# A change to a kernel

A Trainium2 kernel in raw Bass. Each change is traced through the code before it is run; then its result is given, and at the end why.

## The inputs

The reference program's inputs, by name, type and shape:

~~~text
L0_attn_a_x: float32 [32, 256, 128]
L0_attn_a_mu_x: float32 [128]
L0_attn_a_W_x1: float32 [128, 160]
L0_attn_a_W_x2: float32 [128, 5, 32]
L0_attn_a_x_bias: float32 [5, 128]
L0_attn_a_W_r: float32 [128, 64]
L0_attn_a_W_w1: float32 [128, 64]
L0_attn_a_W_w2: float32 [64, 64]
L0_attn_a_b_w2: float32 [64]
L0_attn_a_W_k: float32 [128, 64]
L0_attn_a_W_v: float32 [128, 128]
L0_attn_a_W_g: float32 [128, 128]
L0_attn_a_u: float32 [16, 4]
L0_attn_a_gn_w: float32 [128]
L0_attn_a_gn_b: float32 [128]
L0_attn_a_W_o: float32 [128, 128]
L0_attn_b_wq: float32 [128, 128]
L0_attn_b_bq: float32 [128]
L0_attn_b_wk: float32 [128, 128]
L0_attn_b_bk: float32 [128]
L0_attn_b_wv: float32 [128, 128]
L0_attn_b_bv: float32 [128]
L0_attn_b_wg: float32 [128, 128]
L0_attn_b_bg: float32 [128]
L0_attn_b_wo: float32 [128, 128]
L0_attn_b_bo: float32 [128]
L0_attn_b_wd: float32 [16, 128]
L0_attn_b_bd: float32 [16]
L0_attn_b_gamma: float32 [128]
L0_attn_b_beta: float32 [128]
L0_ffn_router_w: float32 [8, 128]
L0_ffn_w1: float32 [8, 128, 512]
L0_ffn_b1: float32 [8, 512]
L0_ffn_w2: float32 [8, 512, 128]
L0_ffn_b2: float32 [8, 128]
L1_attn_a_A: float32 [128, 128]
L1_attn_a_B_w: float32 [128, 128]
L1_attn_a_C_w: float32 [128, 128]
L1_attn_a_D: float32 [128]
L1_attn_b_Wr: float32 [1024, 128]
L1_attn_b_br: float32 [1024]
L1_attn_b_Wk: float32 [1024, 128]
L1_attn_b_bk: float32 [1024]
L1_attn_b_Wv: float32 [1024, 128]
L1_attn_b_bv: float32 [1024]
L1_attn_b_Wo: float32 [128, 1024]
L1_attn_b_bo: float32 [128]
L1_attn_b_time_decay: float32 [1024]
L1_attn_b_U: float32 [1024]
L1_ffn_w1: float32 [128, 512]
L1_ffn_b1: float32 [512]
L1_ffn_w2: float32 [512, 128]
L1_ffn_b2: float32 [128]
~~~

## The kernel

This version passes the check below. Parts that the changes do not touch are left out, as marked.

~~~python
import concourse.bass as bass
from concourse import mybir
from contextlib import ExitStack
import numpy as np
F32 = mybir.dt.float32
F16 = mybir.dt.float16
BF16 = mybir.dt.bfloat16
U32 = mybir.dt.uint32
ALU = mybir.AluOpType
ACT = mybir.ActivationFunctionType
AX = mybir.AxisListType
P = 128
D = 128
T = 256
# ... lines 15 to 17 left out
GT = 4
NG = TILES // GT
GW = GT * P
# ... lines 21 to 26 left out
    k.sb = lambda name, shape, dt=F32: ctx.enter_context(nc.sbuf_tensor(name, shape, dt))
    k.X = k.sb("X", [P, TILES, D])
    k.ident = k.sb("ident", [P, P])
# ... lines 30 to 36 left out
    k.xn = k.sb("xn", [P, 2, GT, D])
    k.mean_neg = k.sb("mean_neg", [P, TILES])
    k.rstd_all = k.sb("rstd_all", [P, TILES])
    k.shift_all = k.sb("shift_all", [P, TILES])
    return k
LN_TICKS = 2 * GT + 7
def layernorm_dve(k, s, dve, g, slot, xn_free, tile=None):
# ... lines 44 to 47 left out
        nc.vector.bn_stats(k.stats[:, i, :], k.X[:, tile(i), :]).then_inc(s["ln_tick"], 1)
    dve.wait_ge(s["ln_tick"], base + GT)
    mean_e, dev_e, mean_o, dev_o = (k.stats[:, :, j] for j in (1, 2, 4, 5))
    nc.vector.tensor_tensor(k.diff[:], mean_e, mean_o, ALU.subtract).then_inc(s["ln_tick"], 1)
    nc.vector.scalar_tensor_tensor(out=k.dev[:], in0=dev_e, scalar=D * LN_EPS, in1=dev_o, op0=ALU.add, op1=ALU.add).then_inc(s["ln_tick"], 1)
    nc.vector.tensor_tensor(k.mean[:], mean_e, mean_o, ALU.add).then_inc(s["ln_tick"], 1)
    dve.wait_ge(s["ln_tick"], base + GT + 1)
    nc.vector.scalar_tensor_tensor(out=k.diff[:], in0=k.diff[:], scalar=D / 4, in1=k.diff[:], op0=ALU.mult, op1=ALU.mult).then_inc(s["ln_tick"], 1)
    dve.wait_ge(s["ln_tick"], base + GT + 4)
    nc.vector.tensor_tensor(k.dev[:], k.dev[:], k.diff[:], ALU.add).then_inc(s["ln_tick"], 1)
    nc.vector.tensor_scalar(k.mean[:], k.mean[:], 0.5, None, ALU.mult).then_inc(s["ln_tick"], 1)
    dve.wait_ge(s["ln_tick"], base + GT + 5)
    nc.vector.tensor_scalar(k.vareps[:], k.dev[:], 1.0 / D, None, ALU.mult).then_inc(s["ln_tick"], 1)
# ... lines 61 to 66 left out
def layernorm_pool(k, s, pool, g):
    pool.wait_ge(s["ln_tick"], g * LN_TICKS + GT + 7)
    k.nc.gpsimd.tensor_tensor(k.rstd[:], k.vareps[:], k.neg_half[:], ALU.pow).then_inc(s["ln_rstd"], 1)
def at_least(eng, sem, v):
    if not (isinstance(v, int) and v <= 0):
        eng.wait_ge(sem, v)
def sems(nc, ctx, stage, names):
    named = {n: ctx.enter_context(nc.semaphore(stage + n)) for n in names.split()}
    def zero():
        with nc.Block() as block:
            @block.gpsimd
            def _(pool):
                runs = []
                for n in sorted(h.num for h in named.values()):
                    if runs and runs[-1].stop == n:
                        runs[-1] = range(runs[-1].start, n + 1)
                    else:
                        runs.append(range(n, n + 1))
                for run in runs:
                    nc.gpsimd.sem_clear(run)
    ctx.callback(zero)
    return named
def begin_loads(nc, arrive, loads):
    for dst, src in loads:
        nc.sync.dma_start(dst, src).then_inc(arrive, 16)
# ... lines 92 to 94 left out
        block = ctx.enter_context(nc.Block())
        xg = x.rearrange("b (h p) d -> p (b h) d", p=P)
        n = TILES // 4
        half = len(loads) // 2
        @block.sync
        def _(sp):
            nc.sync.dma_start(k.X[:, 0:n, :], xg[:, 0:n, :]).then_inc(s["x"], 16)
            for dst, src in loads[:half]:
                nc.sync.dma_start(dst, src).then_inc(s["w"], 16)
            for q in range(1, 4):
                nc.sync.dma_start(k.X[:, q * n:(q + 1) * n, :], xg[:, q * n:(q + 1) * n, :]).then_inc(x_in, 16)
            sp.wait_ge(s["w"], 16 * len(loads))
            sp.wait_ge(s["x"], 16)
        @block.scalar
        def _(act):
            for dst, src in loads[half:]:
                nc.scalar.dma_start(dst, src).then_inc(s["w"], 16)
        @block.gpsimd
        def _(pool):
            nc.gpsimd.memset(k.neg_half[:], -0.5)
            nc.gpsimd.memset(k.ident[:], 0.0).then_inc(s["zero"], 1)
            pool.wait_ge(s["zero"], 1)
            nc.gpsimd.affine_select(out=k.ident[:], in_=k.ident[:], compare_op=ALU.not_equal, fill=1.0,
                                    base=0, pattern=[[-1, P]], channel_multiplier=1).then_inc(s["ident"], 1)
            pool.wait_ge(s["ident"], 1)
def stage_ffn(nc, k, tag, w1, b1, w2, b2rep, out=None, arrive=None, loads=()):
    HID = w1.shape[1]
    NJ = HID // P
    with ExitStack() as ctx:
        s = sems(nc, ctx, tag, "ln_tick ln_rstd turned xT_ready up_done gelu_done down_done bias_done res_done stored")
        ps = lambda name, shape: ctx.enter_context(nc.psum_tensor(tag + name, shape, F32))
        turn = ps("turn", [P, 2, GW])
        hid = ps("hid", [P, NJ, GW])
        y = ps("y", [P, 2, GW])
        xT = ctx.enter_context(nc.sbuf_tensor(tag + "xT", [P, 2, GW], F32))
        hT = ctx.enter_context(nc.sbuf_tensor(tag + "hT", [P, NJ, GW], F32))
        block = ctx.enter_context(nc.Block())
# ... lines 132 to 135 left out
            def _(sp):
                for a, b in PARTS:
                    sp.wait_ge(s["res_done"], b)
                    nc.sync.dma_start(og[:, a * GT:b * GT, :], k.X[:, a * GT:b * GT, :]).then_inc(s["stored"], 16)
                sp.wait_ge(s["stored"], 16 * len(PARTS))
        if loads:
            @block.sync
            def _(sp):
                begin_loads(nc, arrive, loads)
                sp.wait_ge(arrive, 16 * len(loads))
        @block.vector
        def _(dve):
            def ln(g, slot, wait):
                def xn_free():
                    if wait:
                        dve.wait_ge(s["turned"], g - 1)
                layernorm_dve(k, s, dve, g, slot, xn_free)
            def residual(g, slot):
                dve.wait_ge(s["down_done"], g + 1)
                dve.wait_ge(s["bias_done"], g + 1)
                xg = k.X[:, bass.ds(g * GT, GT), :].rearrange("p a b -> p (a b)")
                nc.vector.tensor_tensor(xg, y[:, slot, :], xg, ALU.add).then_inc(s["res_done"], 1)
# ... lines 158 to 165 left out
        def _(pool):
            layernorm_pool(k, s, pool, 0)
            layernorm_pool(k, s, pool, 1)
            def one(g):
                if g + 2 < NG:
                    layernorm_pool(k, s, pool, g + 2)
                pool.wait_ge(s["ln_tick"], (g + 1) * LN_TICKS)
                xg = k.X[:, bass.ds(g * GT, GT), :]
                nc.gpsimd.tensor_tensor(xg, xg, b2rep[:, None, :].to_broadcast([P, GT, D]), ALU.add).then_inc(s["bias_done"], 1)
            for g in range(0, NG):
                one(g)
        @block.tensor
        def _(pe):
# ... lines 179 to 185 left out
            def up(g, slot, wait):
                pe.wait_ge(s["xT_ready"], g + 1)
                for j in range(NJ):
                    if wait:
                        pe.wait_ge(s["gelu_done"], (g - 1) * NJ + j + 1)
                    nc.tensor.matmul(hid[:, j, :], lhsT=w1[:, j * P:(j + 1) * P], rhs=xT[:, slot, :],
                                     start=True, stop=True).then_inc(s["up_done"], 1)
            def down(g, slot, wait):
                if wait:
                    pe.wait_ge(s["res_done"], g - 1)
                for j in range(NJ):
                    pe.wait_ge(s["gelu_done"], g * NJ + j + 1)
                    for i in range(GT):
                        m = nc.tensor.matmul(y[:, slot, i * P:(i + 1) * P], lhsT=hT[:, j, i * P:(i + 1) * P],
                                             rhs=w2[:, j, :], start=(j == 0 and i == 0), stop=(j == NJ - 1),
                                             skip_group_check=True)
                m.then_inc(s["down_done"], 1)
# ... lines 203 to 209 left out
        def _(act):
# ... lines 211 to 215 left out
            def gelu(g, slot, wait):
                for j in range(NJ):
                    act.wait_ge(s["up_done"], g * NJ + j + 1)
                    if wait and j == 0:
                        act.wait_ge(s["down_done"], g)
                    nc.scalar.activation(hT[:, j, :], hid[:, j, :], ACT.Gelu, bias=b1[:, j:j + 1]).then_inc(s["gelu_done"], 1)
# ... lines 222 to 231 left out
def stage_rwkv(nc, k, tag, w, x_in, arrive, loads):
    with ExitStack() as ctx:
# ... lines 234 to 237 left out
        ps = lambda name, shape: ctx.enter_context(nc.psum_tensor(tag + name, shape, F32))
        sb = lambda name, shape, dt=F32: ctx.enter_context(nc.sbuf_tensor(tag + name, shape, dt))
        vp = ps("vp", [P, 2, GW])
        bank = ps("bank", [P, 5, GW])
        oc = ps("oc", [P, GT, P])
        xT = sb("xT", [P, 2, 2, T + 1])
# ... lines 244 to 254 left out
        S = sb("S", [P, VQ, 2, T + 1])
# ... lines 256 to 284 left out
        at = {name: bank[:, b, :] for name, b in BANK.items()}
# ... lines 286 to 288 left out
        block = ctx.enter_context(nc.Block())
        @block.sync
        def _(sp):
            begin_loads(nc, arrive, loads)
            sp.wait_ge(arrive, 16 * len(loads))
        @block.vector
        def _(dve):
# ... lines 296 to 310 left out
                nc.vector.tensor_tensor(k.diff[:], mean_e, mean_o, ALU.subtract).then_inc(s["ln_tick"], 1)
                nc.vector.scalar_tensor_tensor(out=k.dev[:], in0=dev_e, scalar=D * LN_EPS, in1=dev_o, op0=ALU.add, op1=ALU.add)\
                    .then_inc(s["ln_tick"], 1)
                nc.vector.tensor_tensor(mean[:, u, :], mean_e, mean_o, ALU.add).then_inc(s["ln_tick"], 1)
# ... lines 315 to 318 left out
                nc.vector.tensor_tensor(k.dev[:], k.dev[:], k.diff[:], ALU.add).then_inc(s["ln_tick"], 1)
                nc.vector.tensor_scalar(mean[:, u, :], mean[:, u, :], -0.5, None, ALU.mult).then_inc(s["ln_tick"], 1)
                dve.wait_ge(s["ln_tick"], base + GT + 5)
                nc.vector.tensor_scalar(vareps[:, u, :], k.dev[:], 1.0 / D, None, ALU.mult).then_inc(s["ln_tick"], 1)
# ... lines 323 to 386 left out
            def residual(p):
                dve.wait_ge(s["y_done"], p + 1)
                xg = k.X[:, p * GT:(p + 1) * GT, :].rearrange("p a b -> p (a b)")
                nc.vector.tensor_tensor(xg, at["y"], xg, ALU.add).then_inc(s["res_done"], 1)
# ... lines 391 to 434 left out
                nc.gpsimd.tensor_tensor(rstd[:, u, :], vareps[:, u, :], k.neg_half[:], ALU.pow).then_inc(s["ln_rstd"], 1)
# ... lines 436 to 469 left out
        def _(pe):
# ... lines 471 to 495 left out
                    mm = nc.tensor.transpose(at["turn"][:, i * P:(i + 1) * P], k.xn[:, p % 2, i, :], k.ident[:])
# ... lines 497 to 540 left out
            def out(p):
                pe.wait_ge(s["z_done"], p + 1)
                pe.wait_ge(s["nt_out"], p + 1)
                for i in range(GT):
                    mm = nc.tensor.matmul(at["y"][:, i * P:(i + 1) * P], lhsT=z[:, i * P:(i + 1) * P], rhs=w["a_wo"][:],
                                          start=True, stop=True, skip_group_check=True)
                mm.then_inc(s["y_done"], 1)
            def heads(p):
# ... lines 549 to 556 left out
                for i in range(GT):
                    mm = nc.tensor.matmul(oc[:, i, :], lhsT=cv[:, i * P:(i + 1) * P], rhs=w["a_cent"][:], start=False, stop=True,
                                          skip_group_check=True)
# ... lines 560 to 594 left out
        def _(act):
# ... lines 596 to 640 left out
            def layernorm(p):
# ... lines 642 to 644 left out
                for i in range(GT):
                    mm = nc.scalar.activation(k.xn[:, u, i, :], k.X[:, p * GT + i, :], ACT.Identity, scale=rstd[:, u, i:i + 1],
                                              bias=shift[:, u, i:i + 1])
# ... lines 648 to 696 left out
def retention_project(nc, k, tag, w, scr, VO, XM):
    with ExitStack() as ctx:
# ... lines 699 to 701 left out
        ps = lambda name, shape: ctx.enter_context(nc.psum_tensor(tag + name, shape, F32))
        sb = lambda name, shape, dt=F32: ctx.enter_context(nc.sbuf_tensor(tag + name, shape, dt))
        turn = ps("turn", [P, 2, GW])
# ... lines 705 to 707 left out
        xT = sb("xT", [P, 2, GW])
# ... lines 709 to 718 left out
        block = ctx.enter_context(nc.Block())
# ... lines 720 to 746 left out
        def _(pool):
            for g in range(NG):
                for j in range(2):
                    pool.wait_ge(s["cs_done"], 4 * g + 2 * j + 2)
                    at_least(pool, s["lo_done"], 2 * g - 1 + j)
                    nc.gpsimd.tensor_tensor(rot[:, j, :], cs[:, 2 * j, :], cs[:, 2 * j + 1, :], ALU.add).then_inc(s["rot_done"], 1)
        @block.scalar
        def _(act):
# ... lines 755 to 759 left out
            def normalise(g, slot):
                at_least(act, s["turned"], g - 1)
                for i in range(GT):
                    n = g * GT + i
                    mm = nc.scalar.activation(k.xn[:, slot, i, :], k.X[:, n, :], ACT.Identity, scale=k.rstd_all[:, n:n + 1],
                                              bias=k.shift_all[:, n:n + 1])
# ... lines 766 to 830 left out
def retention_decay(nc, k, tag, w, scr, XM, LD, Qm):
    with ExitStack() as ctx:
        s = sems(nc, ctx, tag, "pre mm th e ld ldd back parts r_out biased")
        BL = B * HB // P
        ps = ctx.enter_context(nc.psum_tensor(tag + "ps", [HB, B], F32))
        sb = lambda name, shape, dt=F32: ctx.enter_context(nc.sbuf_tensor(tag + name, shape, dt))
# ... lines 837 to 843 left out
        block = ctx.enter_context(nc.Block())
        @block.gpsimd
        def _(pool):
            nc.gpsimd.memset(Qm[:], 0.0)
        @block.tensor
        def _(pe):
            nc.tensor.matmul(ps[:], lhsT=w["c_wd"][:], rhs=XM[:], start=True, stop=True).then_inc(s["mm"], 1)
        @block.scalar
        def _(act):
            act.wait_ge(s["pre"], 2)
            act.wait_ge(s["mm"], 1)
            nc.scalar.activation(t[:], ps[:], ACT.Tanh, scale=0.5 / T, bias=hb[:, 0:1]).then_inc(s["th"], 1)
            act.wait_ge(s["th"], 1)
            nc.scalar.activation(t[:], t[:], ACT.Exp, scale=-4 * LN2, bias=ec[:, 0:1]).then_inc(s["e"], 1)
            act.wait_ge(s["e"], 1)
            nc.scalar.preload_act_table_set("natural_log_exp_and_others")
            nc.scalar.activation(t[:], t[:], ACT.Ln, scale=-1.0, bias=1.0).then_inc(s["ld"], 1)
# ... lines 861 to 874 left out
        def _(dve):
            nc.vector.memset(ec[:], -9 * LN2).then_inc(s["pre"], 1)
            nc.vector.tensor_scalar(hb[:], w["c_bd"][:], 0.5, None, ALU.mult).then_inc(s["pre"], 1)
            for g in range(NG):
                xg = k.X[:, g * GT:(g + 1) * GT, :]
# ... lines 880 to 890 left out
def retention_attend(nc, k, tag, w, scr, VO, LD, Qm, mv):
    with ExitStack() as ctx:
# ... lines 893 to 897 left out
        ps = lambda name, shape: ctx.enter_context(nc.psum_tensor(tag + name, shape, F32))
        sb = lambda name, shape, dt=F32: ctx.enter_context(nc.sbuf_tensor(tag + name, shape, dt))
# ... lines 900 to 907 left out
        E = sb("E", [P, 8, 4, P])
# ... lines 909 to 916 left out
        block = ctx.enter_context(nc.Block())
# ... lines 918 to 1089 left out
        def _(act):
# ... lines 1091 to 1099 left out
            def place(b):
                act.wait_ge(s["o_done"], b + 1)
                act.wait_ge(s["vs_done"], b + 1)
                nc.scalar.copy(VO[:, bass.ds(b * 2, 2), :], misc[:, 1:3, :]).then_inc(s["vo_done"], 1)
# ... lines 1104 to 1130 left out
        def _(pool):
# ... lines 1132 to 1136 left out
            def iteration(i, u, last=False):
                b = i * NB + u
                for h in range(HB):
# ... lines 1140 to 1143 left out
                    diag = E[:, h % 8, 0:4:3, :]
# ... lines 1145 to 1153 left out
def retention_finish(nc, k, tag, w, scr, VO, mv):
    with ExitStack() as ctx:
# ... lines 1156 to 1158 left out
        ps = lambda name, shape: ctx.enter_context(nc.psum_tensor(tag + name, shape, F32))
        sb = lambda name, shape, dt=F32: ctx.enter_context(nc.sbuf_tensor(tag + name, shape, dt))
# ... lines 1161 to 1173 left out
        block = ctx.enter_context(nc.Block())
        @block.sync
        def _(sp):
            for g in range(NG):
                at_least(sp, s["z_done"], g - NS + 1)
                nc.sync.dma_start(gate[:, g % NS, :], scr["gate"][:, g * GW:(g + 1) * GW]).then_inc(gin[g % NS], 16)
# ... lines 1180 to 1192 left out
        def _(dve):
# ... lines 1194 to 1213 left out
            def residual(g):
                dve.wait_ge(s["y_done"], g + 1)
                xg = k.X[:, g * GT:(g + 1) * GT, :].rearrange("p a b -> p (a b)")
                nc.vector.tensor_tensor(xg, y[:, g % 2, :], xg, ALU.add).then_inc(s["res_done"], 1)
# ... lines 1218 to 1224 left out
        def _(pool):
            nc.gpsimd.memset(nh[:], -0.5).then_inc(s["nh"], 1)
            pool.wait_ge(s["nh"], 1)
            pool.wait_ge(s["ve"], 1)
            nc.gpsimd.tensor_tensor(rs[:], ve[:], nh[:], ALU.pow).then_inc(s["rst"], 1)
        @block.scalar
        def _(act):
            act.wait_ge(s["ab"], 4)
            for g in range(NG):
                at_least(act, s["z_done"], g - 1)
                for b in range(2):
                    at = 2 * g + b
                    mm = nc.scalar.activation(za[:, g % 2, b * T:(b + 1) * T], VO[:, 2 * at:2 * at + 2, :].rearrange("p a q -> p (a q)"),
                                              ACT.Identity, scale=a[:, at:at + 1], bias=sh[:, at:at + 1])
                mm.then_inc(s["za_done"], 1)
# ... lines 1240 to 1243 left out
def stage_wkv(nc, k, tag, w):
# ... lines 1245 to 1251 left out
    UN = 2 * NCC * 2
    N = NG * UN
    with ExitStack() as ctx:
# ... lines 1255 to 1258 left out
        ps = lambda name, shape: ctx.enter_context(nc.psum_tensor(tag + name, shape, F32))
        sb = lambda name, shape, dt=F32: ctx.enter_context(nc.sbuf_tensor(tag + name, shape, dt))
# ... lines 1261 to 1266 left out
        xT = sb("xT", [P, 2, T + 1])
# ... lines 1268 to 1276 left out
        at_ = sb("at", [P, 4, GW])
# ... lines 1278 to 1293 left out
        block = ctx.enter_context(nc.Block())
# ... lines 1295 to 1298 left out
        place = lambda m: ((m % UN) // 4, m % 2, (m % UN) // 2 % 2)
        carries = lambda g, m: g * (UN // 2) + m // 4 * 2 + m % 2 + 1
        @block.sync
        def _(sp):
            sp.wait_ge(s["pre_v"], 6)
            for dst, row in ((ubk[:], 1), (decay[0:3, :], 0), (decay[3:6, :], 2), (brr[:], 3), (bvr[:], 4)):
                nc.sync.dma_start(dst, terms[row:row + 1, :, :]).then_inc(s["pre_dma"], 16)
            sp.wait_ge(s["pre_dma"], 80)
        @block.vector
        def _(dve):
# ... lines 1309 to 1329 left out
            def ln(g, slot, wait, between=None):
                def xn_free():
                    if between:
                        between()
                    if wait:
                        dve.wait_ge(s["turned"], g - 1)
                layernorm_dve(k, s, dve, g, slot, xn_free)
# ... lines 1337 to 1387 left out
            def residual(g):
                dve.wait_ge(s["y_done"], (g + 1) * UN)
                dve.wait_ge(s["bias_done"], g + 1)
                xg = k.X[:, bass.ds(g * GT, GT), :]
                nc.vector.tensor_tensor(xg, y[:], xg, ALU.add).then_inc(s["res_done"], 1)
# ... lines 1393 to 1403 left out
            def group(g, u, first):
# ... lines 1405 to 1429 left out
        def _(pool):
# ... lines 1431 to 1448 left out
            def group(g, first):
                for m in range(UN):
# ... lines 1451 to 1453 left out
                    if m == 3:
                        pool.wait_ge(s["ln_tick"], (g + 1) * LN_TICKS)
                        xg = k.X[:, bass.ds(g * GT, GT), :]
# ... lines 1457 to 1465 left out
        def _(pe):
            pe.wait_ge(s["pre_v"], 10)
            pe.wait_ge(s["pre_dma"], 80)
            for wn, cc, delta in FOLDS:
                nc.tensor.matmul(delta, lhsT=mean[:], rhs=w[wn][:, cc * GW:(cc + 1) * GW], start=True, stop=False,
                                 skip_group_check=True)
                nc.tensor.matmul(delta, lhsT=share[:], rhs=ROWS[wn][:, cc * GW:(cc + 1) * GW], start=False, stop=True,
                                 skip_group_check=True).then_inc(s["delta_done"], 1)
# ... lines 1474 to 1516 left out
            def out(n, m, free):
                b, cc, h = place(m)
                pe.wait_ge(s["gt_done"], n + 1)
                if m == 0:
                    at_least(pe, s["res_done"], free)
                for c in range(GT):
                    mm = nc.tensor.matmul(y[:, b * 2 + h, :], lhsT=gts[:, m % 2, c, :], rhs=wos[:, cc * GT + c, :],
                                          start=(m == 0 and c == 0), stop=(cc == NCC - 1 and c == GT - 1), skip_group_check=True)
                mm.then_inc(s["y_done"], 1)
# ... lines 1526 to 1565 left out
        def _(act):
# ... lines 1567 to 1600 left out
            def back(n, m):
                act.wait_ge(s["tr_done"], n + 1)
                at_least(act, s["y_done"], n - 1)
                turned = gt[:].rearrange("p (c t) -> p c t", c=GT)
# ... lines 1605 to 1638 left out
NE = 8
CAP = 2 * T // NE + 1
ROUNDS = -(-CAP // 8)
NJH = 4
QB = 4
# ... lines 1644 to 1647 left out
QW = QB * CAP
RB = P // NE
def stage_route(nc, k, tag, w, xn_d, val_d, idx_d):
    with ExitStack() as ctx:
        s = sems(nc, ctx, tag, "ln_tick ln_rstd xn_done turned xT_ready logits stored0 stored1 soft exp_done rows work top0 top1 out")
        ps = lambda name, shape: ctx.enter_context(nc.psum_tensor(tag + name, shape, F32))
        sb = lambda name, shape, dt=F32: ctx.enter_context(nc.sbuf_tensor(tag + name, shape, dt))
        turn = ps("turn", [P, 2, GW])
        lg = ps("lg", [P, TILES, NE])
        rows = ps("rows", [P, 2, T])
        xT = sb("xT", [P, 2, GW])
# ... lines 1659 to 1673 left out
        block = ctx.enter_context(nc.Block())
        @block.sync
        def _(sp):
# ... lines 1677 to 1688 left out
            sp.wait_ge(s["out"], 64)
        @block.vector
        def _(dve):
            def moments(g, u):
                at_least(dve, s["ln_tick"], g * MOMENTS)
                at_least(dve, s["xn_done"], (g - 1) * GT)
                for i in range(GT):
                    nc.vector.bn_stats(k.stats[:, i, :], k.X[:, g * GT + i, :]).then_inc(s["ln_tick"], 1)
                dve.wait_ge(s["ln_tick"], g * MOMENTS + GT)
                mean_e, dev_e, mean_o, dev_o = (k.stats[:, :, j] for j in (1, 2, 4, 5))
                nc.vector.tensor_tensor(k.diff[:], mean_e, mean_o, ALU.subtract).then_inc(s["ln_tick"], 1)
                nc.vector.scalar_tensor_tensor(out=k.dev[:], in0=dev_e, scalar=D * LN_EPS, in1=dev_o, op0=ALU.add, op1=ALU.add)\
                    .then_inc(s["ln_tick"], 1)
                nc.vector.tensor_tensor(mean[:, u, :], mean_e, mean_o, ALU.add).then_inc(s["ln_tick"], 1)
# ... lines 1703 to 1706 left out
                nc.vector.tensor_tensor(k.dev[:], k.dev[:], k.diff[:], ALU.add).then_inc(s["ln_tick"], 1)
                nc.vector.tensor_scalar(mean[:, u, :], mean[:, u, :], 0.5, None, ALU.mult).then_inc(s["ln_tick"], 1)
                dve.wait_ge(s["ln_tick"], g * MOMENTS + GT + 5)
                nc.vector.tensor_scalar(vareps[:, u, :], k.dev[:], 1.0 / D, None, ALU.mult).then_inc(s["ln_tick"], 1)
            def normalise(g, u, wait):
                if wait:
                    dve.wait_ge(s["turned"], g - 1)
                    dve.wait_ge(stored[u], (g - u) * 8)
                dve.wait_ge(s["ln_rstd"], g + 1)
                for i in range(GT):
                    nc.vector.tensor_scalar(k.xn[:, u, i, :], k.X[:, g * GT + i, :], mean[:, u, i:i + 1], rstd[:, u, i:i + 1],
                                            ALU.subtract, ALU.mult).then_inc(s["xn_done"], 1)
# ... lines 1719 to 1730 left out
            nc.vector.tensor_reduce(mx[:], lg[:], AX.X, ALU.max).then_inc(s["soft"], 1)
# ... lines 1732 to 1734 left out
            nc.vector.tensor_reduce(sm[:], ex[:], AX.X, ALU.add).then_inc(s["soft"], 1)
# ... lines 1736 to 1761 left out
        def _(pool):
            for i in range(0, NG // 2):
                for u in range(2):
                    g = i * 2 + u
                    pool.wait_ge(s["ln_tick"], (g + 1) * MOMENTS)
                    nc.gpsimd.tensor_tensor(rstd[:, u, :], vareps[:, u, :], k.neg_half[:], ALU.pow).then_inc(s["ln_rstd"], 1)
        @block.tensor
        def _(pe):
            def turn_in(g, slot, wait):
                pe.wait_ge(s["xn_done"], (g + 1) * GT)
                if wait:
                    pe.wait_ge(s["xT_ready"], g - 1)
                for i in range(GT):
                    mm = nc.tensor.transpose(turn[:, slot, i * P:(i + 1) * P], k.xn[:, slot, i, :], k.ident[:])
                mm.then_inc(s["turned"], 1)
            def logits(g, slot):
                pe.wait_ge(s["xT_ready"], g + 1)
# ... lines 1779 to 1798 left out
        def _(act):
            def evac(g, slot, wait):
                act.wait_ge(s["turned"], g + 1)
                if wait:
                    act.wait_ge(s["logits"], g - 1)
                nc.scalar.copy(xT[:, slot, :], turn[:, slot, :]).then_inc(s["xT_ready"], 1)
# ... lines 1805 to 1811 left out
def stage_experts(nc, k, tag, w, xn_d, val_d, idx_d, arrive, loads):
    with ExitStack() as ctx:
        s = sems(nc, ctx, tag, "const slots cols_ps cols high low stage0 stage1 onehot misc misc_free up_done gelu_done "
                 "down_done y_done sel_done ahead root root_done shift_done")
        ps = lambda name, shape: ctx.enter_context(nc.psum_tensor(tag + name, shape, F32))
        sb = lambda name, shape, dt=F32: ctx.enter_context(nc.sbuf_tensor(tag + name, shape, dt))
        misc = ps("misc", [P, 4, 512])
        hid = ps("hid", [P, 2, 512])
# ... lines 1820 to 1822 left out
        both = sb("both", [B, 2, SL])
# ... lines 1824 to 1829 left out
        xg = sb("xg", [P, 2, NE, QB, CAP])
        hT = sb("hT", [P, 2, NJH, QW])
# ... lines 1832 to 1842 left out
        block = ctx.enter_context(nc.Block())
# ... lines 1844 to 1849 left out
        def _(sp):
            def load(q, slot, wait):
                if wait == 2:
                    sp.wait_ge(s["misc"], 8)
                if wait > 2:
                    sp.wait_ge(s["misc"], first_unit(q - 3) + 8)
# ... lines 1856 to 1869 left out
            sp.wait_ge(s["slots"], 32)
            for u in range(2):
                sp.wait_ge(stage[u], 32 * (NQ // 2))
            sp.wait_ge(arrive, 16 * len(loads))
        @block.gpsimd
        def _(pool):
# ... lines 1876 to 1881 left out
            def inverse(q):
                at = slice(q * W2, (q + 1) * W2)
                pool.wait_ge(s["ahead"], AHEAD * (q + 1))
                nc.gpsimd.tensor_tensor(k.rstd_all[:, at], vareps[:], neg_half[:], ALU.pow).then_inc(s["root_done"], 1)
                pool.wait_ge(s["root_done"], q + 1)
                nc.gpsimd.tensor_tensor(k.shift_all[:, at], k.mean_neg[:, at], k.rstd_all[:, at], ALU.mult).then_inc(s["shift_done"], 1)
# ... lines 1888 to 1898 left out
        def _(dve):
# ... lines 1900 to 1913 left out
            def y_out(q, e):
                dve.wait_ge(s["down_done"], q * NE + e + 1)
                nc.vector.tensor_scalar(yT[:, :, e, :], yp[:, e % 2, 0:QW].rearrange("p (b c) -> p b c", b=QB),
                                        w["m_b2"][:, e:e + 1], None, ALU.add).then_inc(s["y_done"], 1)
# ... lines 1918 to 1932 left out
            def bn(q, i0, i1):
# ... lines 1934 to 1937 left out
                for i in range(i0, i1):
                    nc.vector.bn_stats(st[:, i, :], k.X[:, q * W2 + i, :]).then_inc(s["ahead"], 1)
# ... lines 1940 to 1991 left out
        def _(pe):
# ... lines 1993 to 2005 left out
            def up(q, slot, e, j, later):
                c = e * NJH + j
                if e == 0 and j == 0:
                    pe.wait_ge(s["misc_free"], first_unit(q - 1) + 8 if later else 8)
                if later or c >= 2:
                    pe.wait_ge(s["gelu_done"], q * NE * NJH + c - 1)
                nc.tensor.matmul(hid[:, c % 2, 0:QW], lhsT=w["m_w1"][:, e, j * P:(j + 1) * P],
                                 rhs=xg[:, slot, e, :, :].rearrange("p b c -> p (b c)"), start=True, stop=True)\
                    .then_inc(s["up_done"], 1)
            def down(q, e, j, later):
                pe.wait_ge(s["gelu_done"], q * NE * NJH + e * NJH + j + 1)
                if j == 0 and (later or e >= 2):
                    pe.wait_ge(s["y_done"], q * NE + e - 1)
                mm = nc.tensor.matmul(yp[:, e % 2, 0:QW], lhsT=w["m_w2"][:, e, j, :], rhs=hT[:, e % 2, j, :],
                                      start=(j == 0), stop=(j == NJH - 1))
                if j == NJH - 1:
                    mm.then_inc(s["down_done"], 1)
            def quad(q, u, first, last):
# ... lines 2024 to 2033 left out
                pe.wait_ge(s["y_done"], (q + 1) * NE)
# ... lines 2035 to 2069 left out
        def _(act):
            def high_part(q, slot):
                act.wait_ge(stage[slot], 16 * (q - slot) + 32)
                nc.scalar.copy(xh[:, slot], xs[:, slot]).then_inc(s["high"], 1)
            def quad(q, u, first, last):
                for e in range(NE):
                    if e == 1 and not last:
                        high_part(q + 2, u)
                    for j in range(NJH):
                        c = e * NJH + j
                        act.wait_ge(s["up_done"], q * NE * NJH + c + 1)
                        if j == 0 and (not first or e >= 2):
                            act.wait_ge(s["down_done"], q * NE + e - 1)
                        nc.scalar.activation(hT[:, e % 2, j, :], hid[:, c % 2, 0:QW], ACT.Gelu,
                                             bias=w["m_b1"][:, c:c + 1]).then_inc(s["gelu_done"], 1)
            high_part(0, 0)
            high_part(1, 1)
            quad(0, 0, True, False)
            quad(1, 1, False, False)
            for i in range(1, NQ // 2 - 1):
                for u in range(2):
                    quad(i * 2 + u, u, False, False)
            quad(NQ - 2, 0, False, True)
            quad(NQ - 1, 1, False, True)
# ... lines 2094 to 2145 stand in the diff
                pe.wait_ge(s["xn_done"], n * GT + 2 * half + 2)
                at_least(pe, s["xT_ready"], 2 * (n - 1))
                for i in (2 * half, 2 * half + 1):
                    m = nc.tensor.transpose(turn[:, n % 2, half, i % 2, :], k.xn[:, n % 2, i, :], k.ident[:])
                m.then_inc(s["turned"], 1)
            def seed(c, piece):
                if c % HALF == 0 and piece == 0:
                    pe.wait_ge(s["xT_ready"], 2 * HALF * (c // HALF + 1))
                t = c * CK + piece * SC
                m = nc.tensor.matmul(rec[:, c % 2, piece * SC * B:(piece + 1) * SC * B], lhsT=w["r_b"][:],
                                     rhs=xT[:, :, t:t + SC].rearrange("p b t -> p t b"), start=(piece == 0), stop=False,
                                     skip_group_check=True)
                if piece == SEEDS - 1:
                    m.then_inc(s["seeded"], 1)
            def step(c, t):
                n = c * CK + t
                if n:
                    pe.wait_ge(s["h_done"], n)
                else:
                    pe.wait_ge(s["zero"], 1)
                prev = ring[:, c % 2, t - 1, :] if t else ring[:, 1 - c % 2, CK - 1, :]
                nc.tensor.matmul(rec[:, c % 2, t * B:(t + 1) * B], lhsT=w["r_a"][:], rhs=prev, start=False, stop=True,
                                 skip_group_check=True).then_inc(s["p_done"], 1)
            def out(n, i):
# ... lines 2170 to 2199 stand in the diff
                b, h = place(n)
                act.wait_ge(s["turned"], 2 * n + half + 1)
                nc.scalar.copy(xT[:, b + 2 * half:b + 2 * half + 2, h * P:(h + 1) * P], turn[:, n % 2, half, 0:2, :])\
                    .then_inc(s["xT_ready"], 1)
            def step(c, t):
                n = c * CK + t
                if t == 0:
# ... lines 2207 to 2220 stand in the diff
    rows = lambda w: c(w.reshape(-1, P, w.shape[-1]).transpose(1, 0, 2))
    o = {"x": a["L0_attn_a_x"]}
    o["f_w1"] = a["L1_ffn_w1"]
    o["f_b1"] = col(a["L1_ffn_b1"])
    o["f_w2"] = rows(a["L1_ffn_w2"])
    o["f_b2"] = c(np.broadcast_to(a["L1_ffn_b2"], (P, D)))
    for n, src in (("wr", "Wr"), ("wk", "Wk"), ("wv", "Wv")):
        o["b_" + n] = c(a["L1_attn_b_" + src].T)
    o["b_wo"] = rows(c(a["L1_attn_b_Wo"].T))
    td, u, br, bk, bv = (a["L1_attn_b_" + n] for n in ("time_decay", "U", "br", "bk", "bv"))
    o["b_vec"] = c(np.stack([td, u, u, br, bv]))
    o["b_add"] = c(np.stack([np.zeros_like(bk), bk, np.zeros_like(bk), np.zeros_like(bk), np.zeros_like(bk)]))
    o["b_sgn"] = np.array([[-1.0], [1.0], [-1.0], [1.0], [1.0]], np.float32)
    at = np.arange(P)
    o["b_tri"] = ((at[:, None] < at[None, :]) | (at[None, :] == 0)).astype(np.float32)
    o["b_mask"] = np.stack([at > 0, at >= 0], axis=1).astype(np.float32)
    time = np.stack([at, np.where(at == 0, T - 1, P - 1 + at)])
    o["b_left"] = c(np.stack([T - 1 - time] * 3 + [np.ones_like(time)] * 3).astype(np.float32))
    o["b_bo"] = c(np.broadcast_to(a["L1_attn_b_bo"], (P, D)))
    o["m_router"] = c(a["L0_ffn_router_w"].T)
    o["m_w1"] = c(a["L0_ffn_w1"].transpose(1, 0, 2))
    o["m_b1"] = col(a["L0_ffn_b1"].reshape(-1))
    o["m_w2"] = c(a["L0_ffn_w2"].reshape(NE, NJH, P, D).transpose(2, 0, 1, 3))
    o["m_b2"] = c(a["L0_ffn_b2"].T)
# ... lines 2245 to 2251 stand in the diff
    wx2 = np.zeros((P, 5, D), np.float32)
    for i in range(5):
        at = LR * min(i, 3)
        wx2[at:at + LR, i, :] = a["L0_attn_a_W_x2"][:, i, :].T
    o["a_wx2"] = wx2
    o["a_xb"] = c(a["L0_attn_a_x_bias"].T)
    o["a_ww1"] = a["L0_attn_a_W_w1"]
    twice = lambda v: c(np.concatenate([v, v], axis=1))
    o["a_ww2"] = twice(a["L0_attn_a_W_w2"])
    o["a_bw2"] = c(np.tile(a["L0_attn_a_b_w2"], 2).reshape(P, 1))
    o["a_wr"] = twice(a["L0_attn_a_W_r"])
    o["a_wk"] = twice(a["L0_attn_a_W_k"])
    wv = a["L0_attn_a_W_v"].reshape(D, HA, 2, VQ).transpose(0, 3, 2, 1)
    o["a_wv"] = c(np.repeat(wv[..., None], KD, axis=4).reshape(D, VQ, P))
    o["a_wvv"] = a["L0_attn_a_W_v"]
    o["a_wg"] = a["L0_attn_a_W_g"]
    o["a_u"] = c(np.tile(a["L0_attn_a_u"].reshape(-1), 2).reshape(P, 1))
    o["a_gnw"] = col(a["L0_attn_a_gn_w"])
    o["a_gnb"] = col(a["L0_attn_a_gn_b"])
    o["a_wo"] = a["L0_attn_a_W_o"]
    cent = np.eye(P) - np.kron(np.eye(HA), np.full((VD, VD), 1.0 / VD))
    o["a_cent"] = cent.astype(np.float32)
    rows = cent.reshape(HA, 2, VQ, P).transpose(1, 0, 2, 3)
    o["a_sel"] = np.repeat(rows[:, :, None], KD, axis=2).reshape(P, VQ, P).astype(np.float32)
    o["a_csel"] = np.repeat(np.kron(np.eye(HA), np.ones((1, VD))), KD, axis=0).astype(np.float32)
    p = np.arange(P)
# ... lines 2278 to 2281 left out
    o["c_wqk"] = c(np.stack([q[feat].T, q[swap].T, kk[feat].T, kk[swap].T], axis=1))
    o["c_bqk"] = c(np.stack([bq[feat], bq[swap], bk[feat], bk[swap]], axis=1))
    inv = 1.0 / 10000.0 ** (np.arange(0, HD, 2) / HD)
# ... lines 2285 to 2301 left out
def stage_weights(nc, k, ctx, tag, args, prefix):
    tiles, loads = {}, []
    for name, ap in args.items():
# ... lines 2305 to 2309 left out
        t = ctx.enter_context(nc.sbuf_tensor(tag + name, list(ap.shape), F32))
        tiles[name] = t
        loads.append((t[:], ap))
    return tiles, loads
def hybrid_program(nc, args, out):
    with ExitStack() as top:
        k = open_core(nc, top)
        wf, loads_f = stage_weights(nc, k, top, "w", args, "f_")
# ... lines 2318 to 2320 left out
        scr = retention_scratch(nc)
        arrived = sems(nc, top, "in_", "x m c r b")
        wr, loads_r = stage_weights(nc, k, top, "w", args, "r_")
        x_in = arrived["x"]
        with ExitStack() as moe:
            wm, loads_m = stage_weights(nc, k, moe, "w", args, "m_")
            with ExitStack() as ctx:
                wa, loads_a = stage_weights(nc, k, ctx, "w", args, "a_")
                stage_load(nc, k, args["x"], x_in, loads_a)
                stage_rwkv(nc, k, "a_", wa, x_in, arrived["m"], loads_m)
            with ExitStack() as ctx:
                wc, loads_c = stage_weights(nc, k, ctx, "w", args, "c_")
                stage_moe(nc, k, "m0_", wm, xn_d, val_d, idx_d, arrived["c"], loads_c)
# ... lines 2334 to 2342 stand in the diff
    import concourse.bacc as _bacc
    from concourse import mybir as _mybir
    from concourse.bass_utils import run_bass_kernel_spmd as _run
    nc = _bacc.Bacc("TRN2", target_bir_lowering=False, num_devices=1)
    arrays, args = {}, {}
    for name, a in lay_out({n: np.asarray(v) for n, v in inputs.items()}).items():
        a = np.ascontiguousarray(a)
        arrays["in_" + name] = a
        args[name] = nc.dram_tensor("in_" + name, a.shape, _mybir.dt.from_np(a.dtype), kind="ExternalInput").ap()
    out = nc.dram_tensor("out_x", (B, T, D), F32, kind="ExternalOutput").ap()
    hybrid_program(nc, args, out)
    r = _run(nc, [arrays], core_ids=[0])
    return r.results[0]["out_x"]
~~~

## The check

Each version is built for the chip and then run in the instruction-level simulator with its race detector on. The run must end, and the outputs must be finite and agree with the reference within bounds. A version can fail by a data race, a semaphore race, a deadlock, NaN or inf, wrong values, a read of memory that it has not written, or a refusal by the build. The simulator fills memory that was never written with NaN and refuses most reads of bytes that still belong to an earlier tile. The race detector takes semaphore waits and drains, with what follows from them, as order. Queue order serves between TensorE's matmuls and transposes, except in the row-tile case below; on another engine it does not order a compute instruction's write after an earlier compute instruction's read, whatever the distance. It also counts as data races, when nothing orders them, two engines on one PSUM bank and 32-partition quadrant, reads included; two matmuls from different row tiles of one tiling mode into one bank and quadrant; and two Pool instructions in which different Q7 cores both read or both write the same 16 partitions, the cores being counted from each operand's start partition. A wait on an engine's compute instruction covers its earlier compute instructions. Most reads of SBUF or PSUM bytes last written under another tensor's name are refused, padding included.

## Change 1, to the kernel above

~~~diff
--- before.py
+++ after.py
@@ -2094,52 +2094,111 @@
 def stage_moe(nc, k, tag, w, xn_d, val_d, idx_d, arrive, loads):
     stage_route(nc, k, tag + "r_", w, xn_d, val_d, idx_d)
     stage_experts(nc, k, tag + "x_", w, xn_d, val_d, idx_d, arrive, loads)
-def stage_rnn(nc, k, tag, w):
+def stage_rnn_ffn(nc, k, tag, w, w1, b1, w2, b2rep, arrive, loads):
     CK = GW // B
     NC = T // CK
     HALF = NG // 2
+    HID = w1.shape[1]
+    NJ = HID // P
+    UN = 2 * NJ
+    HW = GW // 2
     with ExitStack() as ctx:
-        s = sems(nc, ctx, tag, "xn_done diag zero turned xT_ready seeded p_done h_done kept y_done res_done")
+        s = sems(nc, ctx, tag, "xn_done zero turned xT_ready seeded p_done h_done kept scaled direct y_done res_done "
+                 "ln_tick ln_rstd fturned fx_ready up_done gelu_done down_done bias_done fres_done")
         ps = lambda name, shape: ctx.enter_context(nc.psum_tensor(tag + name, shape, F32))
         sb = lambda name, shape: ctx.enter_context(nc.sbuf_tensor(tag + name, shape, F32))
         turn = ps("turn", [P, 2, 2, GT, P])
         rec = ps("rec", [P, 2, GW])
-        y = ps("y", [P, 2, GT, D])
+        fy = ps("fy", [P, 2, GW])
+        hid = turn[:, 0].rearrange("p a b c -> p a (b c)")
+        fturn = turn[:, 1, 0]
+        y = turn[:, 1, 1]
         xT = sb("xT", [P, B, T])
         H = sb("H", [P, B, T])
         ring = sb("ring", [P, 2, CK, B])
-        diag = sb("diag", [P, P])
+        xd = sb("xd", [P, 2, GT, D])
+        fxT = sb("fxT", [P, 2, GW])
+        hT = sb("hT", [P, 2, NJ, GW])
         SEEDS = 4
         SC = CK // SEEDS
+        C0 = HALF
+        OUT_AT = (5, 6, 7, 8)
+        TURN_AT = 10
+        END = C0 + NG + 3
         block = ctx.enter_context(nc.Block())
         place = lambda n: (n % HALF * GT, n // HALF)
+        group = lambda n: k.X[:, 2 * place(n)[0] + place(n)[1]:2 * (place(n)[0] + GT - 1) + place(n)[1] + 1:2, :]
+        @block.sync
+        def _(sp):
+            begin_loads(nc, arrive, loads)
+            sp.wait_ge(arrive, 16 * len(loads))
         @block.vector
         def _(dve):
-            nc.vector.tensor_scalar(diag[:], k.ident[:], w["r_d"][:, 0:1], None, ALU.mult).then_inc(s["diag"], 1)
-            def ln(n):
+            def ln(n, m):
                 b, h = place(n)
-                at_least(dve, s["turned"], 2 * (n - 1))
+                at_least(dve, s["turned"], 2 * min(m - 1, NG))
+                at_least(dve, s["scaled"], m - 1 - HALF)
                 for i in range(GT):
                     tile = 2 * (b + i) + h
-                    nc.vector.tensor_scalar(k.xn[:, n % 2, i, :], k.X[:, tile, :], k.rstd_all[:, tile:tile + 1],
+                    nc.vector.tensor_scalar(k.xn[:, m % 2, i, :], k.X[:, tile, :], k.rstd_all[:, tile:tile + 1],
                                             k.shift_all[:, tile:tile + 1], ALU.mult, ALU.add).then_inc(s["xn_done"], 1)
             def residual(n):
+                dve.wait_ge(s["y_done"], n + 1)
+                dve.wait_ge(s["direct"], (n + HALF) % NG + 1)
+                nc.vector.tensor_tensor(group(n), y, group(n), ALU.add).then_inc(s["res_done"], 1)
+            def ffn_ln(n):
                 b, h = place(n)
-                dve.wait_ge(s["y_done"], n + 1)
-                xg = k.X[:, 2 * b + h:2 * (b + GT - 1) + h + 1:2, :]
-                nc.vector.tensor_tensor(xg, y[:, n % 2], xg, ALU.add).then_inc(s["res_done"], 1)
+                def xn_free():
+                    at_least(dve, s["fturned"], n - 1)
+                    if n < 2:
+                        dve.wait_ge(s["scaled"], NG)
+                dve.wait_ge(s["res_done"], n + 1)
+                layernorm_dve(k, s, dve, n, n % 2, xn_free, lambda i: 2 * (b + i) + h)
+            def ffn_residual(n):
+                dve.wait_ge(s["down_done"], n + 1)
+                dve.wait_ge(s["bias_done"], n + 1)
+                nc.vector.tensor_tensor(group(n), fy[:, n % 2, :].rearrange("p (a d) -> p a d", a=GT), group(n), ALU.add)\
+                    .then_inc(s["fres_done"], 1)
             for n in range(NG):
-                ln(n)
-            for n in range(NG):
-                residual(n)
-            dve.wait_ge(s["res_done"], NG)
+                ln(n, n)
+            for n in range(HALF):
+                ln(n, NG + n)
+            for c in range(C0, END):
+                n = c - C0
+                if 0 <= n - 4:
+                    ffn_residual(n - 4)
+                if n < NG:
+                    residual(n)
+                    ffn_ln(n)
+            ffn_residual(NG - 1)
+            dve.wait_ge(s["fres_done"], NG)
         @block.gpsimd
         def _(pool):
-            nc.gpsimd.memset(ring[:, 1, CK - 1, :], 0.0).then_inc(s["zero"], 1)
-            for c in range(NC):
+            def direct(m):
+                n = (m + HALF) % NG
+                pool.wait_ge(s["xn_done"], (HALF + m + 1) * GT)
+                at_least(pool, s["direct"], m - 1)
+                nc.gpsimd.tensor_tensor(xd[:, m % 2], k.xn[:, (HALF + m) % 2], w["r_drep"][:, None, :].to_broadcast([P, GT, D]), ALU.mult)\
+                    .then_inc(s["scaled"], 1)
+                pool.wait_ge(s["scaled"], m + 1)
+                nc.gpsimd.tensor_tensor(group(n), group(n), xd[:, m % 2], ALU.add).then_inc(s["direct"], 1)
+            def keep(c):
                 pool.wait_ge(s["h_done"], (c + 1) * CK)
                 nc.gpsimd.tensor_copy(H[:, :, c * CK:(c + 1) * CK].rearrange("p b t -> p t b"), ring[:, c % 2]).then_inc(s["kept"], 1)
-            pool.wait_ge(s["kept"], NC)
+            def bias(n):
+                pool.wait_ge(s["ln_tick"], (n + 1) * LN_TICKS)
+                nc.gpsimd.tensor_tensor(group(n), group(n), b2rep[:, None, :].to_broadcast([P, GT, D]), ALU.add).then_inc(s["bias_done"], 1)
+            nc.gpsimd.memset(ring[:, 1, CK - 1, :], 0.0).then_inc(s["zero"], 1)
+            for c in range(C0):
+                direct(2 * c)
+                direct(2 * c + 1)
+                keep(c)
+            for n in range(NG):
+                layernorm_pool(k, s, pool, n)
+                bias(n)
+                if C0 + n < NC:
+                    keep(C0 + n)
+            pool.wait_ge(s["bias_done"], NG)
         @block.tensor
         def _(pe):
             def turn_in(n, half):
@@ -2170,30 +2229,58 @@
                 b, h = place(n)
                 if i == 0:
                     pe.wait_ge(s["kept"], (h + 1) * HALF)
-                    at_least(pe, s["res_done"], n - 1)
-                at = slice(h * P, (h + 1) * P)
-                nc.tensor.matmul(y[:, n % 2, i, :], lhsT=xT[:, b + i, at], rhs=diag[:], start=(i == 0), stop=False, skip_group_check=True)
-                m = nc.tensor.matmul(y[:, n % 2, i, :], lhsT=H[:, b + i, at], rhs=w["r_c"][:], start=False, stop=True, skip_group_check=True)
+                    at_least(pe, s["res_done"], n)
+                    if n == 0:
+                        pe.wait_ge(s["xT_ready"], 2 * NG)
+                m = nc.tensor.matmul(y[:, i, :], lhsT=H[:, b + i, h * P:(h + 1) * P], rhs=w["r_c"][:], start=True, stop=True,
+                                     skip_group_check=True)
                 if i == GT - 1:
                     m.then_inc(s["y_done"], 1)
-            pe.wait_ge(s["diag"], 1)
+            def ffn_turn(n):
+                pe.wait_ge(s["ln_tick"], (n + 1) * LN_TICKS)
+                at_least(pe, s["fx_ready"], 2 * n)
+                for i in range(GT):
+                    m = nc.tensor.transpose(fturn[:, i, :], k.xn[:, n % 2, i, :], k.ident[:])
+                m.then_inc(s["fturned"], 1)
+            def up(n, u):
+                j, half = u // 2, u % 2
+                pe.wait_ge(s["fx_ready"], 2 * n + half + 1)
+                at_least(pe, s["gelu_done"], UN * n + u - 1)
+                nc.tensor.matmul(hid[:, u % 2, 0:HW], lhsT=w1[:, j * P:(j + 1) * P],
+                                 rhs=fxT[:, n % 2, half * HW:(half + 1) * HW], start=True, stop=True, skip_group_check=True)\
+                    .then_inc(s["up_done"], 1)
+            def down(n, u):
+                j, half = u // 2, u % 2
+                if u == 0:
+                    at_least(pe, s["fres_done"], n - 1)
+                pe.wait_ge(s["gelu_done"], UN * n + u + 1)
+                for i in (2 * half, 2 * half + 1):
+                    m = nc.tensor.matmul(fy[:, n % 2, i * P:(i + 1) * P], lhsT=hT[:, n % 2, j, i * P:(i + 1) * P], rhs=w2[:, j, :],
+                                         start=(j == 0 and i == 0), stop=(j == NJ - 1), skip_group_check=True)
+                if u == UN - 1:
+                    m.then_inc(s["down_done"], 1)
             for n in range(HALF):
                 for half in range(2):
                     turn_in(n, half)
             for piece in range(SEEDS):
                 seed(0, piece)
-            for c in range(NC):
+            for c in range(END):
+                n = c - C0
                 for t in range(CK):
-                    step(c, t)
+                    if c < NC:
+                        step(c, t)
                     if c + 1 < NC and t % SC == 0:
                         seed(c + 1, t // SC)
                     if c < 4 and t in (6, 7, 13, 14):
                         turn_in(HALF + 2 * c + t // 9, (6, 7, 13, 14).index(t) % 2)
-                    if c >= HALF and t in (6, 7, 9, 10):
-                        out(c - HALF, (6, 7, 9, 10).index(t))
-            for n in range(HALF, NG):
-                for i in range(GT):
-                    out(n, i)
+                    if t % 2 == 0 and 0 <= n - 2 < NG:
+                        up(n - 2, t // 2)
+                    if t % 2 == 1 and 0 <= n - 3:
+                        down(n - 3, t // 2)
+                    if t in OUT_AT and 0 <= n < NG:
+                        out(n, OUT_AT.index(t))
+                    if t == TURN_AT and 0 <= n - 1 < NG:
+                        ffn_turn(n - 1)
         @block.scalar
         def _(act):
             def evac(n, half):
@@ -2207,14 +2294,33 @@
                     at_least(act, s["kept"], c - 1)
                 act.wait_ge(s["p_done"], n + 1)
                 nc.scalar.activation(ring[:, c % 2, t, :], rec[:, c % 2, t * B:(t + 1) * B], ACT.Tanh).then_inc(s["h_done"], 1)
+            def ffn_evac(n, half):
+                act.wait_ge(s["fturned"], n + 1)
+                at_least(act, s["up_done"], UN * (n - 1))
+                nc.scalar.copy(fxT[:, n % 2, half * HW:(half + 1) * HW], fturn[:, 2 * half:2 * half + 2, :].rearrange("p a b -> p (a b)"))\
+                    .then_inc(s["fx_ready"], 1)
+            def gelu(n, u):
+                j, half = u // 2, u % 2
+                if u == 0:
+                    at_least(act, s["down_done"], n - 1)
+                act.wait_ge(s["up_done"], UN * n + u + 1)
+                nc.scalar.activation(hT[:, n % 2, j, half * HW:(half + 1) * HW], hid[:, u % 2, 0:HW], ACT.Gelu,
+                                     bias=b1[:, j:j + 1]).then_inc(s["gelu_done"], 1)
+            nc.scalar.preload_act_table_set("gelu_and_others")
             for n in range(HALF):
                 for half in range(2):
                     evac(n, half)
-            for c in range(NC):
+            for c in range(END):
+                n = c - C0
                 for t in range(CK):
-                    step(c, t)
+                    if c < NC:
+                        step(c, t)
                     if c < 4 and t in (7, 8, 14, 15):
                         evac(HALF + 2 * c + t // 10, (7, 8, 14, 15).index(t) % 2)
+                    if t % 2 == 1 and 0 <= n - 2 < NG:
+                        gelu(n - 2, t // 2)
+                    if t in (TURN_AT + 2, TURN_AT + 4) and 0 <= n - 1 < NG:
+                        ffn_evac(n - 1, (t - TURN_AT) // 4)
 def lay_out(a):
     c = np.ascontiguousarray
     col = lambda v: c(v.reshape(-1, P).T)
@@ -2245,7 +2351,7 @@
     o["r_a"] = c(a["L1_attn_a_A"].T)
     o["r_b"] = c(a["L1_attn_a_B_w"].T)
     o["r_c"] = c(a["L1_attn_a_C_w"].T)
-    o["r_d"] = col(a["L1_attn_a_D"])
+    o["r_drep"] = c(np.broadcast_to(a["L1_attn_a_D"], (P, D)))
     o["a_mux"] = col(a["L0_attn_a_mu_x"])
     o["a_wx1"] = a["L0_attn_a_W_x1"]
     LR = a["L0_attn_a_W_x2"].shape[2]
@@ -2334,9 +2440,8 @@
                 stage_retention(nc, k, "c_", wc, scr)
             stage_moe(nc, k, "m1_", wm, xn_d, val_d, idx_d, arrived["r"], loads_r + loads_f)
         with ExitStack() as ctx:
-            stage_rnn(nc, k, "r_", wr)
             wb, loads_b = stage_weights(nc, k, ctx, "w", args, "b_")
-            stage_ffn(nc, k, "f0_", wf["f_w1"], wf["f_b1"], wf["f_w2"], wf["f_b2"], None, arrived["b"], loads_b)
+            stage_rnn_ffn(nc, k, "r_", wr, wf["f_w1"], wf["f_b1"], wf["f_w2"], wf["f_b2"], arrived["b"], loads_b)
             stage_wkv(nc, k, "b_", wb)
         stage_ffn(nc, k, "f1_", wf["f_w1"], wf["f_b1"], wf["f_w2"], wf["f_b2"], out)
 def kernel(**inputs):
~~~

### Trace

1. The diff, in order.
 - `stage_rnn_ffn` replaces `stage_rnn`, merging the scan with the FFN. It adds semaphores `scaled`, `direct` and the FFN set, and drops `diag`.
 - PSUM: `turn` (4 banks), `rec` (2), `fy` (2). `hid`, `fturn` and `y` are views of `turn`.
 - SBUF: `xd`, `fxT` and `hT` are new.
 - Sync loads the `b_` weights. DVE gains a second `ln` pass, `ffn_ln` and `ffn_residual`.
 - Pool gains `direct`, `bias` and `layernorm_pool`. PE gains `ffn_turn`, `up` and `down`, and `out` loses its diag matmul. ACT gains `ffn_evac`, `gelu` and a table preload.
 - `lay_out` replaces `r_d` with `r_drep`. The program allocates `wb` earlier and drops the `f0_` stage.

2. Constants. `CK = GW // B`, with index lists reaching t=15, gives CK=16 and B=32. So TILES=64, NG=16, HALF=8, NC=16, C0=8, END=27. The old FFN filled PSUM with 2+NJ+2 banks, so NJ=4 fits; then UN=8, which matches `t // 2` over 16 steps. The new PSUM total is 4+2+2=8 banks, exactly the limit.

3. The views of `turn`. Bank pair `turn[:, 0]` is `hid`, `turn[:, 1, 0]` is `fturn`, `turn[:, 1, 1]` is `y`. Can scan transposes or their ACT evacuations still use them? The last `turn_in` is at c=3, t=14, n=8+6+1=15. `out(0, 0)` at c=8 executes `pe.wait_ge(s["xT_ready"], 2 * NG)`, i.e. 32, all evacuations. `ffn_turn(0)` (c=9) and `up(0, 0)` (c=10) follow on PE. The aliasing is closed by that wait.

4. `k.xn` in the scan. `ln(n, m)` writes slot m%2 for m=0..23.
 - Readers are PE for m<16 and Pool `direct(j)` for m=8+j. Slot reuse needs turned >= 2(m-1) and scaled >= m-9.
 - The code has `2 * min(m - 1, NG)` and `m - 1 - HALF`, exactly those. m=10 asks turned 18, scaled 1; m=16 asks 30 and 7; m=23 asks 32 and 14.
 - `direct(0)` waits xn_done 36, which is m=8, n=8; `direct(8)` waits 68, which is m=16, n=0. The group formula `(m + HALF) % NG` agrees.

5. Does `direct` change X before a normalisation reads it? Groups 0..7 are read a second time at m=16..23, and direct(8..15) waits for just those ticks. Groups 8..15 are read once, at m=8..15. `xd` slot reuse waits direct >= m-1, and the add waits scaled >= m+1, so the eight cores are ordered. `residual(n)` waits `(n + HALF) % NG + 1`: 9 for n=0, 16 for n=7, 1 for n=8. Each names the right add. The product with a replicated row equals the old diagonal matmul.

6. `y` has one bank. `out(n, 0)` waits res_done >= n, so residual(n-1) has read it. Four start=True matmuls clear bits bank-wide, but each is a complete product. The Trainium skill's PSUM page says only bits, not data, are cleared, so earlier columns survive.

7. H: `out(0..7)` waits kept 8 and reads time columns 0..127, while keeps 8..15 write 128..255. `out(8)` at c=16 waits kept 16.

8. Can that last wait cycle? keep(15) follows bias(7) on Pool, which needs ffn_ln(7), which needs residual(7), which needs out(7) at PE c=15. DVE first runs ffn_residual(3), needing down(3) at PE c=14. ffn_ln(7) needs fturned >= 6, from ffn_turn(5) at c=14. All precede c=16, so it resolves. For the ring, taking the retained `kept` wait of c-1, chunk 10 needs keep(8), behind bias(0), behind out(0) at c=8. Chunk 15 needs keep(13), behind bias(5), behind out(5) at c=13. No cycle.

9. Early Pool: keep(0) follows direct(1), m=9, needing turned 16, all before PE's chunk loop. direct(3), m=11, needs turned 20, from n=9 at c=0, t=14. keep(7) follows direct(15), m=23, needing scaled 14, already past. It flows.

10. FFN normalisation. `ffn_ln(0)` and `ffn_ln(1)` wait scaled 16, so direct no longer reads xn; later ones wait fturned >= n-1, i.e. n-2 transposed. Ticks per group are 4+7+4=15=LN_TICKS. `layernorm_pool(n)` waits 15n+11, `bias(n)` 15n+15, after DVE's reads of the group. The printed bn_stats uses `tile(i)`; the normalising lines of `layernorm_dve` are left out.

11. `ffn_turn(n)` at chunk 9+n, t=10 waits 15(n+1) ticks and fx_ready 2n. ACT evacuates at t=12 and 14, halves 2//4=0 and 4//4=1. fxT reuse waits up_done 8(n-1), exactly through up(n-2). Reaching those ticks needs ffn_residual(n-4), with down(n-4) at chunk 7+n, and out(n) at chunk 8+n: both earlier on PE. n=15 falls at chunk 24.

12. `up(n, u)` waits fx_ready 2n+half+1 and gelu_done 8n+u-1, freeing bank u%2 after gelu u-2. up(0,0) and up(0,1) skip the latter, covered by step 3. `gelu(n, u)` waits up_done 8n+u+1, and at u=0 down_done n-1 for the hT slot. up(15) is at chunk 25, down(15) at chunk 26, the last trip of END=27.

13. `down`: is the accumulation broken by halves? Only u=0, i=0 starts. Columns i=1,2,3 at j=0 find cleared bits and overwrite; j=1..3 add. Bank n%2 is reused after fres_done n-1, so DVE never reads a bank PE writes. `ffn_residual(n)` waits down_done n+1 and bias_done n+1. DVE covers 0..14 in the loop and 15 after.

14. Legality: Pool operands are all SBUF; DVE tensor_tensor takes one PSUM input; matmul outputs are 128 or 256 fp32 in one bank. All start at partition 0.

15. Table preload: `gelu_and_others` is a set the Trainium skill names. Whether it holds Tanh it does not say, but the skill states that a compiler pass normally places a load before each activation needing one.

16. Space and first writes. Stage tensors are 32+32+4+4+4+16=92 KiB beside X at 32 and small weights, and the MoE weights are already released. The `wb` sizes depend partly on unprinted lines. f_ weights arrived in the `m1_` stage; `r_drep` travels with loads_r. `wb` is written by DMA, waited on in full, and first read in stage_wkv.

17. Weighing: no printed line yields a fault. The riskiest access is `hid`/`fturn`/`y` over `turn`, closed by the xT_ready 32 wait; the riskiest chain, keep(15) behind bias(7), also closes. Residual doubt lies in unprinted layernorm lines and the SBUF total. A pass is forecast.

Verdict before the run: it passes the check (chance of passing: 84 in 100).

### Result

The version passed the check. It also gave the right result on a Trainium2 chip.

## Why change 1 passed

A near version failed with a data race:

~~~text
PsumBankConflict: PSUM bank conflict (core 0): PE WRITE(r_turn) and the earlier Activation READ(r_turn) both use PSUM bank 0, partitions 0-31, and nothing orders them: the earlier instruction is Activation instruction #2421 and engine PE is only synchronized with Activation instructions through #2420.
Prior Instruction I-28706 : ACT Activation wait:S[r_up_done]>=1 out=[dt.float32@r_hT_set:[[4096, 128], [1, 256]]] in=[dt.float32@r_turn_set:[[2048, 128], [1, 256]], dt.float32@wf_b1_set:[[4, 128], [1, 1]], 1, 0] func=ActivationFunctionType.Gelu  update:S[r_gelu_done]++1
[cut]
~~~

From that version to this one:

~~~diff
--- before.py
+++ after.py
@@ -2246,6 +2246,6 @@
                 j, half = u // 2, u % 2
                 pe.wait_ge(s["fx_ready"], 2 * n + half + 1)
-                at_least(pe, s["gelu_done"], UN * n + u - 3)
-                nc.tensor.matmul(hid[:, j % 2, half * HW:(half + 1) * HW], lhsT=w1[:, j * P:(j + 1) * P],
+                at_least(pe, s["gelu_done"], UN * n + u - 1)
+                nc.tensor.matmul(hid[:, u % 2, 0:HW], lhsT=w1[:, j * P:(j + 1) * P],
                                  rhs=fxT[:, n % 2, half * HW:(half + 1) * HW], start=True, stop=True, skip_group_check=True)\
                     .then_inc(s["up_done"], 1)
@@ -2305,5 +2305,5 @@
                     at_least(act, s["down_done"], n - 1)
                 act.wait_ge(s["up_done"], UN * n + u + 1)
-                nc.scalar.activation(hT[:, n % 2, j, half * HW:(half + 1) * HW], hid[:, j % 2, half * HW:(half + 1) * HW], ACT.Gelu,
+                nc.scalar.activation(hT[:, n % 2, j, half * HW:(half + 1) * HW], hid[:, u % 2, 0:HW], ACT.Gelu,
                                      bias=b1[:, j:j + 1]).then_inc(s["gelu_done"], 1)
             nc.scalar.preload_act_table_set("gelu_and_others")
~~~

The place that could most easily break is `hid`, two banks shared by eight half-width products per group. Each product is written by PE and read by a Gelu on ACT, and the check counts two engines on one bank and quadrant as a race when nothing orders them, whichever columns they touch. The PSUM page of the Trainium skill gives the same rule for the chip: guard by bank and quadrant, not by address.

Here `up` writes `hid[:, u % 2, 0:HW]` after `at_least(pe, s["gelu_done"], UN * n + u - 1)`. Product u-2 was the last in that bank, and gelu_done of 8n+u-1 means its Gelu has finished.

The near version used `hid[:, j % 2, half * HW:(half + 1) * HW]` with `u - 3`. Products u=0 and u=1 then share bank 0 in different columns. For n=0, u=1 the wait is on -2, so `at_least` emits nothing, and PE writes bank 0 while the first Gelu may read it. The message names that Gelu by `S[r_up_done]>=1` and reports bank 0 of `r_turn`; the message does not print which product the PE write is, but it can only be u=1, since in the near version the next product in bank 0, u=4, waits for gelu_done 1. The alternating bank and the tighter wait together remove the overlap.

The trace in hindsight. The forecast was right. Step 12 decided it: it ties the bank `u % 2` to `8n+u-1`, "freeing bank u%2 after gelu u-2", which is the guard the near version lacked. Step 17 instead ranked the aliasing over `turn` as riskiest, though that is closed by the wait for 32.

Step 13 is false in "so DVE never reads a bank PE writes": `y` is also read by DVE, and `fy[:, n % 2]` banks are written by PE and read by DVE in turn; the true fact is never at the same time, by the `fres_done`, `down_done`, `res_done` and `y_done` waits. Step 14 is also false in "matmul outputs are 128 or 256 fp32": the scan's `step` writes `t * B:(t + 1) * B`, 32 columns, which is still within one bank.

Steps 10 and 16 left the unprinted `layernorm_dve` lines and the space total open, and step 15 the contents of the Gelu table set; the pass settles the first two. The right chip result shows that Tanh and Gelu found the tables they needed in this run, but not whether one set holds both.

To carry over. When a PSUM tile is split into half-bank pieces between TensorE and ScalarE, check which bank each piece lands in and that the write waits for the last read of that whole bank, not just of its own columns.
